# A change to a kernel

A Trainium2 kernel in raw Bass. Each change is traced through the code before it is run; then its result is given, and at the end why.

## The inputs

From the reference program:

~~~python
kernel_name = 'mk_seq_postln_d1_jaxref_r4_2717a1'
~~~

The reference program's inputs, by name, type and shape:

~~~text
L0_attn_x: float32 [16, 1024, 256]
L0_attn_Wq: float32 [256, 256]
L0_attn_bq: float32 [256]
L0_attn_Wk: float32 [256, 256]
L0_attn_bk: float32 [256]
L0_attn_Wv: float32 [256, 256]
L0_attn_bv: float32 [256]
L0_attn_Wo: float32 [256, 256]
L0_attn_bo: float32 [256]
L0_ffn_W1: float32 [1024, 256]
L0_ffn_b1: float32 [1024]
L0_ffn_W2: float32 [256, 1024]
L0_ffn_b2: float32 [256]
~~~

## The kernel

This version passes the check below. Parts that the changes do not touch are left out, as marked.

~~~python
import numpy as np
import concourse.bass as bass
from concourse import mybir
from contextlib import ExitStack
B, S, D = 16, 1024, 256
H, HD = 16, 16
F = 1024
P = 128
G = 4
HG = H // G
TQ = S // G
TL = TQ // P
TT = S // P
KC = D // P
FT = F // P
QH = 2
NQ = S // QH
STEPS = QH * TT
VW = HD + 1
PARTS = 2
TERMS = 3
ROWS = TERMS * HD
MROWS = 2
UPPER = P // 2
RING = 3
SC_BANKS = 2
MS_BANKS = 3
HALF = HG // 2
Q_PARTS = [0, 0, 1]
K_PARTS = [0, 1, 0]
# ... lines 31 to 39 stand in the diff
SPLIT_STEP = 14
SECOND_SPLIT_STEP = 5
RECIP_AT = (10, 3)
# ... lines 43 to 50 stand in the diff
    batch, quarter = (b + 1, g + 2) if g < 2 else (b + 2, g - 2)
    return [] if batch >= B else [(batch, quarter)]
def projected_next(b, g):
    return projected(b + (g + 1) // G, (g + 1) % G)[:1]
def jobs_at(b, g, step, tail):
    found = projected(b, g)
    jobs = [("tail", (b - 1, g), TAIL_JOBS[step])] if tail and step in TAIL_JOBS else []
    return jobs + [("proj", at, table[step]) for at, table in zip(found, PROJ_JOBS.get(len(found), [])) if step in table]
# ... lines 59 to 86 stand in the diff
END_STEPS = """new recip 0, new t3, old f0, new sum 0, old f1, new sum 1, new stats 0, old f2, new stats 1, new moments 0, old f3,
               old g0, old g1, old g2, old g3, new t4, after sum 0, after sum 1, after stats 0, after stats 1,
               after moments 0""".replace("\n", " ")
def end_steps():
    for quarter in range(G + 1):
        for step in END_STEPS.split(", "):
            kind, name = step.strip().split(" ", 1)
            at = quarter if kind == "new" else quarter - 1
            if 0 <= at < G:
                yield kind, at, name
def wait_used(engine, semaphore, count):
    if count > 0:
        engine.wait_ge(semaphore, count)
def build(nc, x, xt, wqk, bqk, wv, bvc, wo, bo, w1, b1, w2, b2, rope, ident, out):
# ... lines 101 to 105 left out
    AX = mybir.AxisListType
    qk_d = nc.dram_tensor("qk_parts", (B, 2, D, PARTS, S), fp32).ap()
# ... lines 108 to 115 stand in the diff
        def pb(name, shape):
            return ctx.enter_context(nc.psum_tensor(name, shape, fp32))
# ... lines 118 to 120 left out
        ones = sb("ones", [P, P])
        wqk_r = [sb(f"wqk_r{i}", [P, KC, 2, 2, P], fp32r) for i in range(2)]
        bqk_sb = sb("bqk_sb", [P, 2, 2])
        wv_r = [sb(f"wv_r{i}", [P, KC, D], fp32r) for i in range(2)]
        wo_sb = sb("wo_sb", [P, KC, D])
        w1_sb = sb("w1_sb", [P, KC, F], fp32r)
        w2_sb = sb("w2_sb", [P, FT, D], fp32r)
        b1_sb = sb("b1_sb", [P, FT])
        bvc_sb = sb("bvc_sb", [P, KC])
        bo_sb = sb("bo_sb", [P, D])
        b2_sb = sb("b2_sb", [P, D])
        cs_sb = sb("cs_sb", [P, 2, S])
# ... lines 133 to 144 left out
        parts = sb("parts", [P, 2, 2, PARTS, TQ], fp32r)
        v_st = sb("v_st", [P, G, TL, HG, VW])
        qa = [sb(f"qa{i}", [P, HALF, S], fp32r) for i in range(RING)]
# ... lines 148 to 151 left out
        mxp = [sb(f"mxp{i}", [P, 2, HG * TT]) for i in range(2)]
        mx = sb("mx", [P, HG * TT])
        mxt = sb("mxt", [P, HG * TT])
        neg = sb("neg", [P, HG * TT])
        nm = sb("nm", [P, MROWS, HG * TT], fp32r)
# ... lines 157 to 174 left out
        y2 = sb("y2", [P, TL, D])
# ... lines 176 to 181 left out
        sc = [pb(f"sc{i}", [P, NQ]) for i in range(SC_BANKS)]
        ms = [pb(f"ms{i}", [P, 512]) for i in range(MS_BANKS)]
        ob = pb("ob", [P, NQ])
        job = [pb(f"job{i}", [P, 512]) for i in range(2)]
        free_banks = sc + ms
        first_banks = {"e": job, "o": sc, "v": ms}
        first_x = [xt_sb, xn, xb, y]
        first_r = [xt_r] + [[part[:, 2 * n:2 * n + 2, :] for part in hid_r] for n in range(G - 1)]
        steady_rot = [rot[:, :, i, :] for i in range(2)]
        first_rot = [steady_rot, [part[:, :, :] for part in hid]] * 2
        first_parts = [parts, w1_sb[:, :, :].rearrange("p i (e a t) -> p i e a t", e=2, a=PARTS),
                       w2_sb[:, :, :].rearrange("p (i n) d -> p i (n d)", i=2).rearrange("p i (e a t) -> p i e a t", e=2, a=PARTS), parts]
        scratch = qa[2][:, :, :].rearrange("p h t -> p (h t)")
# ... lines 195 to 201 stand in the diff
            xn_loaded xb_done h1b_done y2_done stats2_done moments2_done var2_done rstd2_done centred res_done out_stored""".split()
        s = {n: sem(n) for n in names}
# ... lines 204 to 207 left out
        at_stored = [sem(f"at_stored{i}") for i in range(QH)]
        def upto(b, g, each, n):
            return b * (G * each) + (g * each + n)
# ... lines 211 to 218 left out
        def operand(ring, b, g, j, rows):
            base = j // HALF * UPPER
# ... lines 221 to 231 left out
        def rotate_even(wait, engine, b, g, into=steady_rot):
            cos, sin = table_of(g)
            wait_used(wait, s["roped"], upto(b, g, 2, 0))
            wait_used(wait, s["parts_done"], upto(b, g, 1, 0) if b else g - 1)
            wait.wait_ge(s["even_taken"], upto(b, g, 2, 2))
            engine.tensor_tensor(into[0], ev_sb[:, :, :], cos, ALU.mult).then_inc(s["products"], 1)
            engine.tensor_tensor(into[1], ev_sb[:, :, :], sin, ALU.mult).then_inc(s["products"], 1)
        def rotate_odd(wait, engine, b, g):
# ... lines 240 to 242 left out
            tt(os_[:, :, :], od_sb[:, :, :], sin, ALU.mult).then_inc(s["products"], 1)
            tt(oc[:, :, :], od_sb[:, :, :], cos, ALU.mult).then_inc(s["products"], 1)
        def add_products(wait, engine, b, g, into=steady_rot, out_=parts):
# ... lines 246 to 256 left out
            tt(into[1], into[1], oc[:, :, :], ALU.add).then_inc(s["roped"], 1)
        def split(wait, engine, b, g):
            tt = engine.tensor_tensor
            wait.wait_ge(s["roped"], upto(b, g, 2, 2))
            tt(parts[:, :, :, 1, :], rot[:, :, :, :], parts[:, :, :, 0, :], ALU.subtract).then_inc(s["parts_done"], 1)
        def split_first_parts(wait, engine, g):
            wait.wait_ge(s["roped"], 2 * g + 2)
            out_ = first_parts[g]
            for e in range(2):
                last = engine.tensor_tensor(out_[:, :, e, 1, :], first_rot[g][e], out_[:, :, e, 0, :], ALU.subtract)
            last.then_inc(s["parts_done"], 1)
        @block.sync
        def _(sp):
# ... lines 270 to 276 left out
            def proj_out(b, g):
# ... lines 278 to 280 left out
                sp.wait_ge(s["parts_done"], upto(b, g, 1, 1))
                for i in range(2):
                    sp.dma_start(
                        qk_d[b, i].rearrange("(p e) a t -> p (e a) t", e=2)[:, :, g * TQ:(g + 1) * TQ],
                        (parts if b else first_parts[g])[:, i].rearrange("p e a t -> p (e a) t").bitcast(fp32)
                    ).then_inc(s["parts_stored"] if b else first_stored[g], 16)
            def load_rows(b, g, tokens, loaded):
                for i, ring, order in ((1, ka, K_PARTS), (0, qa, Q_PARTS)):
                    rows = qk_d[b, i, g * HG * HD:(g + 1) * HG * HD].rearrange("(u h r) a t -> u a r h t", u=2, r=HD)
                    for half in range(2):
                        for n, a in enumerate(order):
                            base = half * UPPER + n * HD
                            sp.dma_start(ring[slot_of(b, g)][base:base + HD, :, tokens].bitcast(fp32), rows[half, a][:, :, tokens]
                                         ).then_inc(loaded, 16)
            def load_qk(b, g):
# ... lines 296 to 298 left out
                wait_used(sp, s["s2_ready"], upto(b, g, HG * STEPS, (1 - RING) * HG * STEPS))
                load_rows(b, g, slice(0, S), qk_loaded[slot_of(b, g)])
# ... lines 301 to 329 stand in the diff
            def tail_in(b, g):
                wait_used(sp, s["xb_done"], upto(b, g, 1, 0))
                sp.dma_start(xn[:, :, :], x[b, g * TQ:(g + 1) * TQ].rearrange("(t p) f -> p t f", p=P)
                             ).then_inc(s["xn_loaded"], 16)
            def attention_in(b, g):
                heads = at_d[b].rearrange("g (j c) s -> (g j) c s", c=P // HG)[:, :, g * TQ:(g + 1) * TQ]
                sp.wait_ge(at_stored[g // QH], upto(b, G, 16, 0))
                sp.dma_start(den[:, :], heads[:, HD, :].rearrange("h (t c) -> h t c", c=H * TQ // P)).then_inc(s["den_loaded"], 16)
                wait_used(sp, s["att_done"], upto(b, g, 1, 0))
                for c in range(KC):
                    sp.dma_start(ao[:, c, :], heads[c * H // KC:(c + 1) * H // KC, 0:HD, :]).then_inc(s["o_loaded"], 16)
# ... lines 341 to 343 left out
                for c in range(KC):
                    sp.dma_start(ar[:, c, :], rd_d[b, g, c * H // KC:(c + 1) * H // KC].unsqueeze(1).broadcast_to([H // KC, HD, TQ])
                                 ).then_inc(s["rd_loaded"], 16)
            def tail_out(b, g):
                sp.wait_ge(s["res_done"], upto(b, g, 1, 1))
                sp.dma_start(out[b, g * TQ:(g + 1) * TQ].rearrange("(t p) f -> p t f", p=P), y2[:, :, :]
                             ).then_inc(s["out_stored"], 16)
            def unit(b, g, tail, last, first, tail_before):
                proj = projected(b, g)
                if len(proj) > 1:
                    proj_in(*proj[1])
                if not (last and g >= 2):
                    load_qk(b + (g + 2) // G, (g + 2) % G)
                if not (first and g == 0):
                    store_attention(b + (g - 1) // G, (g - 1) % G, 1)
                if not (last and g == G - 1):
                    load_v(b + (g + 1) // G, (g + 1) % G)
                if tail if g else tail_before:
# ... lines 362 to 369 stand in the diff
                    proj_in(*at)
                store_attention(b, g, 0)
# ... lines 372 to 378 stand in the diff
                for g in range(G):
                    unit(b, g, tail, last, first, tail_before)
            first_in(0)
            sp.dma_start(wqk_raw.rearrange("p (c i e m) -> p c i e m", c=KC, i=2, e=2), wqk).then_inc(s["weights_loaded"], 16)
            sp.dma_start(bqk_sb[:, :, :], bqk).then_inc(s["weights_loaded"], 16)
            sp.dma_start(wv_raw.rearrange("p (c f) -> p c f", c=KC), wv.rearrange("(c p) f -> p c f", p=P)).then_inc(s["weights_loaded"], 16)
# ... lines 385 to 388 left out
            sp.dma_start(prob[0][:, :, :].rearrange("p h q -> p (h q)").rearrange("p (c f) -> p c f", c=KC),
# ... lines 390 to 392 left out
            sp.dma_start(id_sb[:, :], ident).then_inc(s["consts_loaded"], 16)
            sp.dma_start(wo_sb[:, :, :], wo.rearrange("(c p) f -> p c f", p=P)).then_inc(s["consts_loaded"], 16)
            sp.dma_start(bo_sb[:, :], bo.partition_broadcast(P)).then_inc(s["consts_loaded"], 16)
            sp.dma_start(b2_sb[:, :], b2.partition_broadcast(P)).then_inc(s["consts_loaded"], 16)
            sp.dma_start(b1_sb[:, :], b1).then_inc(s["consts_loaded"], 16)
            sp.dma_start(bvc_sb[:, :], bvc).then_inc(s["consts_loaded"], 16)
            for g in range(G):
                if g == 2:
                    proj_in(1, 0)
                elif g == G - 1:
# ... lines 403 to 405 left out
                    load_rows(0, 0, slice(0, NQ), s["first_rows"])
# ... lines 407 to 409 left out
            load_rows(0, 0, slice(NQ, S), qk_loaded[0])
# ... lines 411 to 417 stand in the diff
            for b in range(2, B - 2):
# ... lines 419 to 432 left out
        def _(pe):
# ... lines 434 to 542 left out
            def maximum(tiles):
                for b, g, at, n in tiles:
                    j, qt, kh = tile_of(n)
                    if at == 0:
                        pe.wait_ge(qk_loaded[slot_of(b, g)], loads_of(b, g))
                    wait_used(pe, s["s1_taken"], upto(b, g, NS1, at + 1 - MS_BANKS))
                    nc.tensor.matmul(ms[upto(b, g, NS1, at) % MS_BANKS][:, :], operand(qa, b, g, j, ROWS)[:, qt * P:(qt + 1) * P],
                                     operand(ka, b, g, j, ROWS)[:, kh * 512:(kh + 1) * 512], start=True, stop=True
                                     ).then_inc(s["s1_ready"], 1)
# ... lines 552 to 561 stand in the diff
                                 ).then_inc(s["s2_ready"], 1)
                maximum(tiles)
            def weigh(b, g, st_):
                qh, tt = st_ // TT, st_ % TT
# ... lines 566 to 569 left out
                pe.wait_ge(s["exp_done"], upto(b, g, HG * STEPS, HG * (st_ + 1)))
                if tt == 0:
                    wait_used(pe, s["o_taken"], upto(b, g, QH, qh))
                for j in range(HG):
                    last = nc.tensor.matmul(ob[32 * j:32 * j + VW, :], v_sb[g % 2][:, tt, j, :], prob[st_ % 2][:, j, :],
                                            start=(tt == 0), stop=(tt == TT - 1))
                last.then_inc(s["pv_done"], 1)
            def weigh_before(b, g, st_, first):
# ... lines 578 to 581 left out
            def run(job_, free):
# ... lines 583 to 585 left out
                if name[0] == "g":
                    part = int(name[1])
# ... lines 588 to 591 left out
            def batch(b, tail=True, last=False, first=False):
                free = [("bias_folded", 1), ("ternary_done", 2)] + ([("t6_taken", upto(b, 0, TL, -G * TL))] if tail else [])
                for g in range(G):
                    nxt = not (last and g == G - 1)
                    for st_ in range(STEPS):
                        jobs = jobs_at(b, g, st_, tail)
                        tiles = [maximum_tiles(b, g, 4 * st_ + n, last) for n in range(4)]
                        for j in range(HG):
                            scores(b, g, st_, j, tiles[j])
# ... lines 601 to 603 left out
                            if j == (3 if jobs else 1):
                                weigh_before(b, g, st_, first)
# ... lines 606 to 608 left out
            for g in range(G):
                for kind in ("e", "o", "v"):
                    frees[kind] = whole(proj_job, 0, g, kind, frees[kind], first_r[g], first_banks[kind])
            for name in ("even_taken", "odd_taken", "v_taken"):
                pe.wait_ge(s[name], 2 * G)
            pe.wait_ge(s["abs_summed"], 2)
# ... lines 615 to 634 stand in the diff
                batch(b)
            batch(B - 2)
            batch(B - 1, last=True)
            weigh(B - 1, G - 1, STEPS - 1)
            pe.wait_ge(s["exp_done"], B * G * HG * STEPS)
            pe.wait_ge(s["s1_taken"], B * G * NS1)
            pe.wait_ge(s["o_taken"], B * G * QH)
            frees = {job[0].name: [("t6_taken", upto(B - 1, 0, TL, 0))]}
            for kind, g, name in end_steps():
                if name[0] in "tfg" and name[1].isdigit():
                    bank = banks_of(name, True)[0].name
                    if name[0] == "g":
                        if name == "g3":
                            for phase in range(2):
                                frees[bank] = second_layer(B - 1, g, phase, range(FT), frees.get(bank, []) if phase == 0 else [], True)
                    elif name == "t4":
                        frees[bank] = tail_job(B - 1, g, name, 0, frees.get(bank, []), True)
# ... lines 652 to 654 left out
        def _(act):
# ... lines 656 to 658 left out
            def exps(b, g, st_, j):
                n = 4 * st_ + j
                act.wait_ge(s["s2_ready"], upto(b, g, HG * STEPS, n + 1))
                if j == 0 and not (b == 0 and g == 0 and st_ < 2):
                    act.wait_ge(s["pv_done"], upto(b, g, STEPS, st_ - 1))
                nc.scalar.activation(prob[st_ % 2][:, j, :], sc[upto(b, g, HG * STEPS, n) % SC_BANKS][:, :], ACT.Exp
                                     ).then_inc(s["exp_done"], 1)
            def take_outputs(b, g, qh):
                act.wait_ge(s["pv_done"], upto(b, g, STEPS, (qh + 1) * TT))
                wait_used(act, at_stored[qh], upto(b, g, 16, 0))
                nc.scalar.activation(at_st[qh][:, :], ob[:, :], ACT.Copy).then_inc(s["o_taken"], 1)
# ... lines 670 to 676 left out
            def proj_job(b, g, name, tiles=(0,), banks=job):
                if name == "v1":
# ... lines 679 to 684 left out
                    done.then_inc(s["v_taken"], len(tiles))
                elif name in ("e1", "o1"):
# ... lines 687 to 693 left out
                    done.then_inc(s[full + "_taken"], len(tiles))
# ... lines 695 to 760 left out
            act.wait_ge(s["consts_loaded"], 96)
            act.wait_ge(s["ternary_done"], 2)
            batch(0, tail=False, first=True)
# ... lines 764 to 769 left out
            for kind, g, name in end_steps():
                tail_job(B - 1, g, name, True)
        @block.vector
        def _(dve):
# ... lines 774 to 796 stand in the diff
                if tl:
                    dve.wait_ge(s["stats" + tag], upto(b, g, TL, tl))
# ... lines 799 to 803 left out
            def take_key_half(b, g, name):
                if name == "v1":
                    dve.wait_ge(s["v_ready"], upto(b, g, 1, 1))
                    wait_used(dve, s["v_stored"], upto(b, g, 16, 0))
                    nc.vector.tensor_copy(v_st[:, :, 1, :, 0:HD], job[1][:, TQ:TQ + D].rearrange("p (g h c) -> p g h c", g=G, h=HG)
                                          ).then_inc(s["v_taken"], 1)
                elif name in ("e1", "o1"):
# ... lines 811 to 830 left out
            def first_norm(b, g, step):
                if step is None:
                    return
                kind, tl = step.split()[0], int(step.split()[-1])
# ... lines 835 to 841 left out
            def second_norm(b, g, step, end=False):
                if step is None:
                    return
                kind, tl = step.split()[0], int(step.split()[-1])
                if kind == "sum":
                    wait_used(dve, s["out_stored"], upto(b, g, 16, 0))
                    add_residual(b, g, tl, "t6", "h1b_done", h1b, y2, banks_of("g3", end))
                elif kind == "stats":
                    statistics(b, g, tl, "t6_taken", y2, st2, "2_done")
                else:
                    moments_of(b, g, st2, mv2, "2_done")
            def batch(b, tail=True, last=False, tail_before=True):
                for g in range(G):
                    nxt = not (last and g == G - 1)
                    before = b - 1 + (g - 1) // G, (g - 1) % G
                    for st_ in range(STEPS):
                        for part in range(4):
                            maximum(maximum_tiles(b, g, 4 * st_ + part, last))
                            if tail if g else tail_before:
# ... lines 861 to 870 stand in the diff
                                second_norm(b - 1, g, SECOND_SUMS.get((st_, part)))
                            for stage, at, name in jobs_at(b, g, st_, tail):
                                if stage == "proj" and part == 1:
                                    take_key_half(*at, name)
# ... lines 875 to 881 stand in the diff
                    dve.wait_ge(s["s1_ready"], i + 1)
                    nc.vector.reduce_max(mxp[0][:, kh, j * TT + qt:j * TT + qt + 1], free_banks[i % len(free_banks)][:, :], AX.X).then_inc(s["s1_taken"], 1)
            nc.vector.memset(ob[:, :], 0.0).then_inc(s["ob_zero"], 1)
            nc.vector.memset(v_st[:, :, :, :, :].rearrange("p g t h c -> p (g t h c)"), 1.0)
            nc.vector.memset(ones[:, :], 1.0).then_inc(s["ones_set"], 1)
            for n, (w, raw) in enumerate(((wqk_r, wqk_raw), (wv_r, wv_raw))):
                high, low = (part[:, :, :, :, :].rearrange("p c i e m -> p (c i e m)") if n == 0 else
                             part[:, :, :].rearrange("p c f -> p (c f)") for part in w)
# ... lines 890 to 892 left out
            dve.wait_ge(s["rope_loaded"], 16)
            for g in range(G):
# ... lines 895 to 911 stand in the diff
                                    ).then_inc(s["thr_half"], 1)
            dve.wait_ge(s["thr_half"], 1)
            nc.vector.tensor_scalar(thr[:, 0, :], thr[:, 1, :], 0.5, None, ALU.mult).then_inc(s["thr_half"], 1)
            dve.wait_ge(s["thr_half"], 2)
            nc.vector.tensor_scalar(thr[:, 1, :], thr[:, 0, :], -1.0, None, ALU.mult).then_inc(s["thresholds_set"], 1)
            dve.wait_ge(s["thresholds_set"], 1)
            for i, w in enumerate((w1_sb, w2_sb)):
# ... lines 919 to 922 left out
                nc.vector.tensor_scalar(scratch, raw, thr[:, 1, i:i + 1], None, ALU.is_lt).then_inc(s["signs_done"], 1)
# ... lines 924 to 929 stand in the diff
                batch(b)
            batch(B - 2)
            batch(B - 1, last=True)
            for step in SECOND_NORM.values():
                second_norm(B - 2, G - 1, step)
            for kind, g, name in end_steps():
                if kind == "after":
                    second_norm(B - 1, g, name, True)
                elif name == "recip 0":
                    if g > 0:
                        invert(B - 1, g)
                elif kind == "old" and name[0] == "f":
                    take_hidden(B - 1, g, int(name[1]), banks_of(name, True)[1][:, 0:TQ])
                elif kind == "new" and name != "t4" and not name.startswith("t3"):
                    first_norm(B - 1, g, name)
        @block.gpsimd
        def _(pool):
            def add_bias(b, g, src_done, n, src, bias, dst, used, done):
                pool.wait_ge(s[src_done], n)
                wait_used(pool, s[used], upto(b, g, TL, 0))
                for tl in range(TL):
                    last = nc.gpsimd.tensor_tensor(dst[:, tl, :], src[:, tl, :], bias[:, :], ALU.add)
# ... lines 952 to 960 left out
            def sum_x(b, g):
                add_bias(b, g, "xn_loaded", upto(b, g, 16, 16), xn, bo_sb, xb, "t3_taken", "xb_done")
            def sum_h1(b, g):
                add_bias(b, g, "h1_done", upto(b, g, 1, 1), h1, b2_sb, h1b, "t6_taken", "h1b_done")
            def power(b, g, moments, var, dst, tag):
                pool.wait_ge(s["moments" + tag], upto(b, g, TL, TL))
# ... lines 967 to 982 stand in the diff
                    pool.wait_ge(s[f"f_{side}_taken"], upto(b, g, FT // 2, n + 1))
                two = slice(2 * n, 2 * n + 2)
# ... lines 985 to 994 left out
            def normalise(b, g):
                pool.wait_ge(s["o_loaded"], upto(b, g, KC * 16, KC * 16))
                pool.wait_ge(s["rd_loaded"], upto(b, g, KC * 16, KC * 16))
                wait_used(pool, s["t3_ready"], upto(b, g, 1, 0))
                nc.gpsimd.tensor_tensor(att_t[:, :, :], ao[:, :, :], ar[:, :, :], ALU.mult).then_inc(s["att_done"], 1)
            def finish_first_norm(b, g):
                power(b, g, mv, ve, rstd, "_done")
                pool.wait_ge(s["rstd_done"], upto(b, g, 1, 1))
                each = [P, TL, D]
                nc.gpsimd.tensor_tensor(h1[:, :, :], y[:, :, :], mv[:, :, 0:1].broadcast_to(each), ALU.subtract
                                        ).then_inc(s["h1_centred"], 1)
                pool.wait_ge(s["h1_centred"], upto(b, g, 1, 1))
                nc.gpsimd.tensor_tensor(h1[:, :, :], h1[:, :, :], rstd[:, :].unsqueeze(2).broadcast_to(each), ALU.mult
                                        ).then_inc(s["h1_done"], 1)
            def finish_second_norm(b, g):
                power(b, g, mv2, ve2, rstd2, "2_done")
                pool.wait_ge(s["rstd2_done"], upto(b, g, 1, 1))
                each = [P, TL, D]
                nc.gpsimd.tensor_tensor(y2[:, :, :], y2[:, :, :], mv2[:, :, 0:1].broadcast_to(each), ALU.subtract
                                        ).then_inc(s["centred"], 1)
                pool.wait_ge(s["centred"], upto(b, g, 1, 1))
                nc.gpsimd.tensor_tensor(y2[:, :, :], y2[:, :, :], rstd2[:, :].unsqueeze(2).broadcast_to(each), ALU.mult
                                        ).then_inc(s["res_done"], 1)
            def unit(b, g, tail, tail_before, last):
                proj = projected(b, g)
                if tail if g else tail_before:
# ... lines 1021 to 1033 stand in the diff
                    add_products(pool, nc.gpsimd, *at)
                for at in proj[1:]:
# ... lines 1036 to 1054 stand in the diff
                    split_x(*at)
                if prepared(b, g)[0] >= 0:
                    normalise(*prepared(b, g))
            def batch(b, tail=True, tail_before=True, last=False):
                for g in range(G):
                    unit(b, g, tail, tail_before, last)
# ... lines 1061 to 1064 left out
            for i in range(2 * RING):
                if i in (0, 2):
                    split_first(i)
                    split_first(i + 1)
                    pool.wait_ge(s["xt_low"], i + 2)
# ... lines 1070 to 1076 stand in the diff
            pool.wait_ge(s["consts_loaded"], 96)
            pool.wait_ge(s["rope_loaded"], 16)
            pool.wait_ge(s["powers_set"], 3)
            split_maxima(0, 0, 0)
            pool.wait_ge(s["bias_folded"], 1)
# ... lines 1082 to 1109 left out
def kernel(**inputs):
# ... lines 1111 to 1136 left out
    args = [nc.dram_tensor(n, v.shape, mybir.dt.from_np(v.dtype), kind="ExternalInput").ap() for n, v in arrays.items()]
    args.append(nc.dram_tensor("out", (B, S, D), mybir.dt.float32, kind="ExternalOutput").ap())
# ... lines 1139 to 1141 left out
~~~

## The check

Each version is built for the chip and then run in the instruction-level simulator with its race detector on. The run must end, and the outputs must be finite and agree with the reference within bounds. A version can fail by a data race, a semaphore race, a deadlock, NaN or inf, wrong values, a read of memory that it has not written, or a refusal by the build. The simulator fills memory that was never written with NaN and refuses most reads of bytes that still belong to an earlier tile.

## Change 1, to the kernel above

~~~diff
--- before.py
+++ after.py
@@ -31,9 +31,9 @@
 EPS = 1e-5
 Q_SCALE = HD ** -0.5
 NS1 = HG * TT * 2
-MAX_AHEAD = 5
-FIRST_HALF = NS1 // 2
-FIRST_STEPS = 4
+OWN_STEPS = 4
+HALF_TILES = NS1 // QH
+IN_WAIT = 12
 PROJ_JOBS = {1: [{2: "e0", 3: "e1", 4: "o0", 5: "o1", 6: "v0", 7: "v1"}],
              2: [{0: "e0", 1: "e1", 2: "o0", 3: "o1", 4: "v0", 5: "v1"}, {8: "e0", 9: "e1", 10: "o0", 11: "o1", 12: "v0", 13: "v1"}]}
 TAIL_JOBS = {0: "t3a", 1: "t3b", 6: "t4", 8: "f0", 9: "f1", 10: "f2", 11: "f3", 12: "g0", 13: "g1", 14: "g2", 15: "g3"}
@@ -43,8 +43,8 @@
 FIRST_NORM = {(1, 1): "sum 0", (1, 2): "sum 1", (2, 2): "stats 0", (4, 0): "stats 1", (4, 2): "moments 0"}
 SECOND_SUMS = {(15, 1): "sum 0", (15, 2): "sum 1"}
 SECOND_NORM = {(0, 1): "stats 0", (0, 3): "stats 1", (2, 0): "moments 0"}
-MAXIMA_AT = {(STEPS - MAX_AHEAD, 0): "combine", (STEPS - MAX_AHEAD, 1): "turn"}
-FIRST_MAXIMA_AT = {(FIRST_STEPS, 0): "combine", (FIRST_STEPS, 1): "turn"}
+MAXIMA_AT = {(OWN_STEPS, 0): "combine 1", (OWN_STEPS, 1): "turn 1",
+             (OWN_STEPS + TT, 0): "combine 0", (OWN_STEPS + TT, 1): "turn 0"}
 def projected(b, g):
     if b == 0 and g < 2:
         return [(1, 2 * g), (1, 2 * g + 1)]
@@ -59,28 +59,32 @@
 def prepared(b, g):
     return (b - (g < G - 1), (g + 1) % G)
 def maximum_tiles(b, g, n, last):
-    before = 4 * (STEPS - MAX_AHEAD)
-    if b == g == 0 and n < before:
-        return FIRST_TILES[n]
-    ahead = 1 if n < before else 2
-    if last and g + ahead >= G:
+    own = 4 * OWN_STEPS
+    if n < own:
+        if b == g == 0:
+            return FIRST_TILES[n]
+        return [(b, g, NS1 - own + n, NS1 - own + n)]
+    if last and g == G - 1:
         return []
-    at = (n + 4 * MAX_AHEAD) % (4 * STEPS)
-    return [(b + (g + ahead) // G, (g + ahead) % G, at, at)]
+    return [(b + (g + 1) // G, (g + 1) % G, n - own, n - own)]
 def in_first_unit():
-    parts = []
-    for unit, begin, slots in ((0, FIRST_HALF, 4 * FIRST_STEPS), (1, 0, 4 * (STEPS - MAX_AHEAD - FIRST_STEPS))):
-        at, each = begin, (NS1 - begin) // 2
-        for n in range(slots):
-            p = n // 4 * 2 + n % 2
-            tiles = []
-            for i in range(p * each // (slots // 2), (p + 1) * each // (slots // 2)):
-                tiles.append((0, unit, at, begin + 4 * (i // 2) + 2 * (n // 2 % 2) + i % 2))
-                at += 1
-            parts.append(tiles)
+    begin, at, parts = HALF_TILES + IN_WAIT, HALF_TILES + IN_WAIT, []
+    own = 4 * OWN_STEPS
+    for n in range(own):
+        tiles = []
+        for i in [begin + n] + ([begin + own + n % 4] if n % 4 == n // 4 else []):
+            tiles.append((0, 0, at, i))
+            at += 1
+        parts.append(tiles)
     return parts
 FIRST_TILES = in_first_unit()
-FIRST_ORDER = [*range(0, FIRST_HALF, 2), *range(1, FIRST_HALF, 2)]
+FIRST_ORDER = [*range(0, HALF_TILES, 2), *range(1, HALF_TILES, 2)]
+def maxima_of(b, g, part):
+    if part is None:
+        return None
+    kind, qh = part.split()[0], int(part.split()[1])
+    ahead = 1 - qh
+    return kind, b + (g + ahead) // G, (g + ahead) % G, qh
 def tile_of(n):
     k, upper = n // 4, n % 4 < 2
     return HALF * upper + k // (TT // 2) % HALF, k // TT * (TT // 2) + k % (TT // 2), n % 2
@@ -108,8 +112,7 @@
     v_d = nc.dram_tensor("v_ones", (B, G, P, TT * HG * VW), fp32).ap()
     at_d = nc.dram_tensor("attention", (B, G, P, S), fp32).ap()
     rd_d = nc.dram_tensor("reciprocals", (B, G, H, TQ), fp32).ap()
-    m_d = nc.dram_tensor("maxima", (B, G, MROWS, HG * S), fp32).ap()
-    first_m_d = nc.dram_tensor("first_maxima", (MROWS, HG * S), fp32).ap()
+    m_d = nc.dram_tensor("maxima", (B, G, QH, MROWS, HG * S), fp32).ap()
     with ExitStack() as ctx:
         def sb(name, shape, dt=fp32):
             return ctx.enter_context(nc.sbuf_tensor(name, shape, dt))
@@ -195,7 +198,7 @@
         names = """weights_loaded weights_high weights_low xt_high xt_low rope_loaded bias_scaled bias_spread bias_ready bias_folded consts_loaded w1_loaded w2_loaded abs_summed sums_ready thresholds_set thr_half signs_done ternary_done
             ones_set halves_done rows_set powers_set xt_loaded v_half even_ready even_taken odd_ready odd_taken v_ready v_taken roped products
             rotated parts_done parts_stored v_stored
-            first_rows first_m_stored first_m_loaded mx_cleared m_stored m_loaded s1_ready s1_taken max_done mx_turned negated high_done mx_taken
+            first_rows mx_cleared m_stored m_loaded s1_ready s1_taken max_done mx_turned negated high_done mx_taken
             s2_ready exp_done pv_done o_taken ob_zero
             o_loaded den_loaded recip_done rd_stored rd_loaded att_done t3_ready t3_taken y_done stats_done moments_done
             var_done rstd_done h1_centred h1_done t4_ready t4_taken split_high split_low f_ready f_even_taken f_odd_taken hid_high hid_low t6_ready t6_taken
@@ -301,29 +304,18 @@
             def load_v(b, g):
                 sp.dma_start(v_sb[g % 2][:, :, :, :].rearrange("p t h c -> p (t h c)"), v_d[b, g]
                              ).then_inc(v_loaded[g % 2], 16)
-            def move_maxima(b, g):
-                sp.wait_ge(s["mx_taken"], upto(b, g, 1, 2))
+            def move_maxima(b, g, qh):
+                sp.wait_ge(s["mx_taken"], upto(b, g, QH, qh + 1))
                 for m in range(MROWS):
-                    sp.dma_start(m_d[b, g, m].rearrange("(r q c) -> q r c", q=P // 32, c=32), nm[:, m, :].bitcast(fp32)
+                    sp.dma_start(m_d[b, g, qh, m].rearrange("(r q c) -> q r c", q=P // 32, c=32), nm[:, m, :].bitcast(fp32)
                                  ).then_inc(s["m_stored"], 16)
-                sp.wait_ge(s["m_stored"], upto(b, g, 32, 32))
-                queries = slice(0 if b or g else NQ, S)
+                sp.wait_ge(s["m_stored"], upto(b, g, QH * 32, (qh + 1) * 32))
+                queries = slice(qh * NQ, (qh + 1) * NQ)
                 for half in range(2):
                     base = half * UPPER + ROWS
                     sp.dma_start(qa[slot_of(b, g)][base:base + MROWS, :, queries].bitcast(fp32),
-                                 m_d[b, g][:, half * HALF * S:(half + 1) * HALF * S].rearrange("m (h t) -> m h t", t=S)[:, :, queries]
+                                 m_d[b, g, qh][:, half * HALF * S:(half + 1) * HALF * S].rearrange("m (h t) -> m h t", t=S)[:, :, queries]
                                  ).then_inc(s["m_loaded"], 16)
-            def move_first_maxima():
-                sp.wait_ge(s["mx_taken"], 1)
-                for m in range(MROWS):
-                    sp.dma_start(first_m_d[m].rearrange("(r q c) -> q r c", q=P // 32, c=32), nm[:, m, :].bitcast(fp32)
-                                 ).then_inc(s["first_m_stored"], 16)
-                sp.wait_ge(s["first_m_stored"], 32)
-                for half in range(2):
-                    base = half * UPPER + ROWS
-                    sp.dma_start(qa[0][base:base + MROWS, :, 0:NQ].bitcast(fp32),
-                                 first_m_d[:, half * HALF * S:(half + 1) * HALF * S].rearrange("m (h t) -> m h t", t=S)[:, :, 0:NQ]
-                                 ).then_inc(s["first_m_loaded"], 16)
             def store_attention(b, g, qh):
                 sp.wait_ge(s["o_taken"], upto(b, g, QH, qh + 1))
                 sp.dma_start(at_d[b, g, :, qh * NQ:(qh + 1) * NQ], at_st[qh][:, :]).then_inc(at_stored[qh], 16)
@@ -362,8 +354,7 @@
                     tail_out(b - 1 + (g - 1) // G, (g - 1) % G)
                 if prepared(b, g)[0] >= 0:
                     tail_in(*prepared(b, g))
-                if first and g == 0:
-                    move_maxima(b, g)
+                move_maxima(b, g, 1)
                 if len(proj) > 1:
                     proj_out(*proj[0])
                 for at in projected_next(b, g):
@@ -372,7 +363,7 @@
                 if prepared(b, g)[0] >= 0:
                     attention_in(*prepared(b, g))
                 if not (last and g == G - 1):
-                    move_maxima(b + (g + 1) // G, (g + 1) % G)
+                    move_maxima(b + (g + 1) // G, (g + 1) % G, 0)
                 for at in proj[-1:]:
                     proj_out(*at)
             def batch(b, tail=True, last=False, first=False, tail_before=True):
@@ -411,7 +402,7 @@
             sp.wait_ge(s["v_stored"], 16 * G)
             load_v(0, 0)
             load_qk(0, 1)
-            move_first_maxima()
+            move_maxima(0, 0, 0)
             sp.wait_ge(s["ternary_done"], 2)
             batch(0, tail=False, first=True, tail_before=False)
             batch(1, tail_before=False)
@@ -552,10 +543,8 @@
             def scores(b, g, st_, j, tiles):
                 qh, tt = st_ // TT, st_ % TT
                 n = 4 * st_ + j
-                if b == g == n == 0:
-                    pe.wait_ge(s["first_m_loaded"], 32)
-                elif n == (0 if b or g else HG * TT):
-                    pe.wait_ge(s["m_loaded"], upto(b, g, 32, 32))
+                if n % (HG * TT) == 0:
+                    pe.wait_ge(s["m_loaded"], upto(b, g, QH * 32, (qh + 1) * 32))
                 wait_used(pe, s["exp_done"], upto(b, g, HG * STEPS, n + 1 - SC_BANKS))
                 nc.tensor.matmul(sc[upto(b, g, HG * STEPS, n) % SC_BANKS][:, :], operand(ka, b, g, j, ROWS + MROWS)[:, tt * P:(tt + 1) * P],
                                  operand(qa, b, g, j, ROWS + MROWS)[:, qh * NQ:(qh + 1) * NQ], start=True, stop=True
@@ -615,20 +604,21 @@
             nc.tensor.matmul(job[0][:, 0:2], ones[:, :], asum[:, :], start=True, stop=True).then_inc(s["sums_ready"], 1)
             pe.wait_ge(s["first_rows"], 16 * QK_DMAS)
             for i, n in enumerate(FIRST_ORDER):
-                if i == FIRST_HALF // 2:
-                    pe.wait_ge(s["consts_loaded"], 96)
-                    pe.wait_ge(s["bias_spread"], KC)
-                    for c in range(KC):
-                        last = nc.tensor.matmul(job[1][:, 0:D], y2[:, c, 0:P], wo_sb[:, c, :], start=(c == 0), stop=(c == KC - 1))
-                    last.then_inc(s["bias_ready"], 1)
+                if i == HALF_TILES // 2:
                     pe.wait_ge(qk_loaded[0], loads_of(0, 0))
                 wait_used(pe, s["s1_taken"], i + 1 - len(free_banks))
                 j, qt, kh = tile_of(n)
                 nc.tensor.matmul(free_banks[i % len(free_banks)][:, :], operand(qa, 0, 0, j, ROWS)[:, qt * P:(qt + 1) * P],
                                  operand(ka, 0, 0, j, ROWS)[:, kh * 512:(kh + 1) * 512], start=True, stop=True
                                  ).then_inc(s["s1_ready"], 1)
-            pe.wait_ge(s["s1_taken"], FIRST_HALF)
+            pe.wait_ge(s["consts_loaded"], 96)
+            pe.wait_ge(s["bias_spread"], KC)
+            for c in range(KC):
+                last = nc.tensor.matmul(job[1][:, 0:D], y2[:, c, 0:P], wo_sb[:, c, :], start=(c == 0), stop=(c == KC - 1))
+            last.then_inc(s["bias_ready"], 1)
+            pe.wait_ge(s["s1_taken"], HALF_TILES)
             pe.wait_ge(s["rows_set"], 2 * RING)
+            maximum([(0, 0, n, n) for n in range(HALF_TILES, HALF_TILES + IN_WAIT)])
             batch(0, tail=False, first=True)
             batch(1)
             for b in range(2, B - 2):
@@ -774,23 +764,22 @@
             def maximum(tiles):
                 for b, g, at, n in tiles:
                     j, qt, kh = tile_of(n)
-                    if at == 0:
-                        wait_used(dve, s["max_done"], upto(b, g, 1, 0))
-                    elif b == g == 0 and at == FIRST_HALF:
-                        dve.wait_ge(s["max_done"], 1)
+                    if at % HALF_TILES == 0:
+                        wait_used(dve, s["max_done"], upto(b, g, QH, at // HALF_TILES + 1 - 2 * QH))
                     dve.wait_ge(s["s1_ready"], upto(b, g, NS1, at + 1))
                     nc.vector.reduce_max(mxp[(b * G + g) % 2][:, kh, j * TT + qt:j * TT + qt + 1], ms[upto(b, g, NS1, at) % MS_BANKS][:, :], AX.X
                                          ).then_inc(s["s1_taken"], 1)
-            def combine(b, g, seen=NS1, turn=1):
-                dve.wait_ge(s["s1_taken"], upto(b, g, NS1, seen))
-                wait_used(dve, s["mx_turned"], upto(b, g, 1, turn))
-                nc.vector.reduce_max(mx[:, :], mxp[(b * G + g) % 2][:, :, :].rearrange("p k n -> p n k"), AX.X).then_inc(s["max_done"], 1)
-            def take_maxima(b, g, part, seen=NS1, turn=1):
-                if part == "combine":
-                    combine(b, g, seen, turn)
-                elif part == "turn":
-                    dve.wait_ge(s["max_done"], upto(b, g, 1, turn + 1))
-                    wait_used(dve, s["mx_taken"], upto(b, g, 1, turn))
+            def take_maxima(kind, b, g, qh):
+                tiles = slice(qh * TT // QH, (qh + 1) * TT // QH)
+                if kind == "combine":
+                    dve.wait_ge(s["s1_taken"], upto(b, g, NS1, (qh + 1) * HALF_TILES))
+                    wait_used(dve, s["mx_turned"], upto(b, g, QH, qh))
+                    nc.vector.reduce_max(mx[:, :].rearrange("p (j t) -> p j t", t=TT)[:, :, tiles],
+                                         mxp[(b * G + g) % 2][:, :, :].rearrange("p k (j t) -> p j t k", t=TT)[:, :, tiles, :],
+                                         AX.X).then_inc(s["max_done"], 1)
+                else:
+                    dve.wait_ge(s["max_done"], upto(b, g, QH, qh + 1))
+                    wait_used(dve, s["mx_taken"], upto(b, g, QH, qh))
                     nc.vector.transpose(mxt[:, :], mx[:, :]).then_inc(s["mx_turned"], 1)
             def statistics(b, g, tl, src_done, src, stats, tag):
                 dve.wait_ge(s[src_done], upto(b, g, TL, tl + 1))
@@ -861,10 +850,9 @@
                                 second_norm(*before, SECOND_NORM.get((st_, part)))
                             if tail:
                                 first_norm(b - 1, g, FIRST_NORM.get((st_, part)))
-                            if b == g == 0:
-                                take_maxima(b, g, FIRST_MAXIMA_AT.get((st_, part)))
-                            if nxt:
-                                take_maxima(b + (g + 1) // G, (g + 1) % G, MAXIMA_AT.get((st_, part)))
+                            chain = maxima_of(b, g, MAXIMA_AT.get((st_, part)))
+                            if chain and (nxt or chain[3] == 1):
+                                take_maxima(*chain)
                             if (st_, part) == RECIP_AT and prepared(b, g)[0] >= 0:
                                 invert(*prepared(b, g))
                             if tail:
@@ -875,7 +863,7 @@
                                 elif name in ("f1", "f3") and part in (1, 2):
                                     p = part - 1
                                     take_hidden(*at, int(name[1]) - 1 + p, job[1][:, p * TQ:(p + 1) * TQ])
-            nc.vector.memset(mxp[0][:, :, :], 0.0).then_inc(s["mx_cleared"], 1)
+            nc.vector.memset(mx[:, :], 0.0).then_inc(s["mx_cleared"], 1)
             def first_maxima(begin, end):
                 for i in range(begin, end):
                     j, qt, kh = tile_of(FIRST_ORDER[i])
@@ -895,17 +883,8 @@
                 rotate_even(dve, nc.vector, 0, g, first_rot[g])
                 rotate_odd(dve, nc.vector, 0, g)
                 add_products(dve, nc.vector, 0, g, first_rot[g], first_parts[g])
-            dve.wait_ge(s["mx_cleared"], 1)
-            first_maxima(0, FIRST_HALF // 2)
-            dve.wait_ge(s["consts_loaded"], 96)
-            for c in range(KC):
-                nc.vector.tensor_scalar(y2[:, c, 0:P], ones[:, :], bvc_sb[:, c:c + 1], None, ALU.mult
-                                        ).then_inc(s["bias_spread"], 1)
-            dve.wait_ge(s["bias_ready"], 1)
-            nc.vector.tensor_tensor(bo_sb[:, :], job[1][:, 0:D], bo_sb[:, :], ALU.add).then_inc(s["bias_folded"], 1)
-            first_maxima(FIRST_HALF // 2, FIRST_HALF)
-            for part in MAXIMA_AT.values():
-                take_maxima(0, 0, part, FIRST_HALF, 0)
+            dve.wait_ge(s["parts_done"], G - 1)
+            split_first_parts(dve, nc.vector, G - 1)
             dve.wait_ge(s["abs_summed"], 2)
             dve.wait_ge(s["sums_ready"], 1)
             nc.vector.tensor_scalar(thr[:, 1, :], job[0][:, 0:2], 1.0 / (D * F), EPS, ALU.mult, ALU.add
@@ -924,6 +903,17 @@
                 dve.wait_ge(s["signs_done"], i + 1)
                 nc.vector.scalar_tensor_tensor(out=w[:, :, :].rearrange("p c f -> p (c f)"), in0=raw, scalar=thr[:, 0, i:i + 1], in1=scratch,
                                                op0=ALU.is_gt, op1=ALU.subtract).then_inc(s["ternary_done"], 1)
+            first_maxima(0, HALF_TILES)
+            dve.wait_ge(s["mx_cleared"], 1)
+            for kind in ("combine", "turn"):
+                take_maxima(kind, 0, 0, 0)
+            dve.wait_ge(s["consts_loaded"], 96)
+            for c in range(KC):
+                nc.vector.tensor_scalar(y2[:, c, 0:P], ones[:, :], bvc_sb[:, c:c + 1], None, ALU.mult
+                                        ).then_inc(s["bias_spread"], 1)
+            maximum([(0, 0, n, n) for n in range(HALF_TILES, HALF_TILES + IN_WAIT)])
+            dve.wait_ge(s["bias_ready"], 1)
+            nc.vector.tensor_tensor(bo_sb[:, :], job[1][:, 0:D], bo_sb[:, :], ALU.add).then_inc(s["bias_folded"], 1)
             batch(0, tail=False, tail_before=False)
             batch(1, tail_before=False)
             for b in range(2, B - 2):
@@ -967,16 +957,13 @@
                 nc.gpsimd.tensor_tensor(var[:, :], moments[:, :, 1], eps_sb[:, :], ALU.add).then_inc(s["var" + tag], 1)
                 pool.wait_ge(s["var" + tag], upto(b, g, 1, 1))
                 nc.gpsimd.tensor_tensor(dst[:, :], var[:, :], half_sb[:, :], ALU.pow).then_inc(s["rstd" + tag], 1)
-            def split_maxima(b, g, turn=1):
-                pool.wait_ge(s["mx_turned"], upto(b, g, 1, turn + 1))
+            def split_maxima(b, g, qh):
+                pool.wait_ge(s["mx_turned"], upto(b, g, QH, qh + 1))
                 nc.gpsimd.tensor_tensor(neg[:, :], zeros[:, :], mxt[:, :], ALU.subtract).then_inc(s["negated"], 1)
-                pool.wait_ge(s["negated"], upto(b, g, 1, turn + 1))
-                if b == g == 0 and turn:
-                    pool.wait_ge(s["first_m_stored"], 32)
-                else:
-                    wait_used(pool, s["m_stored"], upto(b, g, 32, 0))
+                pool.wait_ge(s["negated"], upto(b, g, QH, qh + 1))
+                wait_used(pool, s["m_stored"], upto(b, g, QH * 32, qh * 32))
                 nc.gpsimd.tensor_copy(nm[:, 0, :], neg[:, :]).then_inc(s["high_done"], 1)
-                pool.wait_ge(s["high_done"], upto(b, g, 1, turn + 1))
+                pool.wait_ge(s["high_done"], upto(b, g, QH, qh + 1))
                 nc.gpsimd.tensor_tensor(nm[:, 1, :], neg[:, :], nm[:, 0, :], ALU.subtract).then_inc(s["mx_taken"], 1)
             def split_hidden(b, g, n):
                 for side in ("even", "odd"):
@@ -1021,13 +1008,12 @@
                     finish_second_norm(b - 1 + (g - 1) // G, (g - 1) % G)
                 for at in proj[:1]:
                     rotate_even(pool, nc.gpsimd, *at)
+                split_maxima(b, g, 1)
                 if tail:
                     finish_first_norm(b - 1, g)
                     sum_h1(b - 1, g)
                 for at in proj[:1]:
                     rotate_odd(pool, nc.gpsimd, *at)
-                if b == g == 0:
-                    split_maxima(b, g)
                 if tail:
                     split_first_norm(b - 1, g)
                 for at in proj[:1]:
@@ -1036,19 +1022,19 @@
                     split_x(*at)
                     split(pool, nc.gpsimd, *proj[0])
                     rotate_even(pool, nc.gpsimd, *at)
-                    split_maxima(b + (g + 1) // G, (g + 1) % G)
                     rotate_odd(pool, nc.gpsimd, *at)
+                    split_maxima(b + (g + 1) // G, (g + 1) % G, 0)
                     add_products(pool, nc.gpsimd, *at)
                 if tail:
                     split_hidden(b - 1, g, 0)
                     split_hidden(b - 1, g, 1)
                 if prepared(b, g)[0] >= 0:
                     sum_x(*prepared(b, g))
-                if not (last and g == G - 1) and len(proj) < 2:
-                    split_maxima(b + (g + 1) // G, (g + 1) % G)
                 if tail:
                     split_hidden(b - 1, g, 2)
                     split_hidden(b - 1, g, 3)
+                if not (last and g == G - 1) and len(proj) < 2:
+                    split_maxima(b + (g + 1) // G, (g + 1) % G, 0)
                 for at in proj[-1:]:
                     split(pool, nc.gpsimd, *at)
                 for at in projected_next(b, g):
@@ -1070,7 +1056,7 @@
                 base = i % 2 * UPPER
                 nc.gpsimd.memset(ka[i // 2][base + ROWS - HD:base + UPPER, :, :].bitcast(fp32), 1.0).then_inc(s["rows_set"], 1)
                 pool.wait_ge(s["rows_set"], i + 1)
-            for g in range(G):
+            for g in range(G - 1):
                 split_first_parts(pool, nc.gpsimd, g)
             split_x(1, 0)
             pool.wait_ge(s["xt_low"], G + 1)
~~~

### Trace

1. The hunks in order.
   - Constants: `OWN_STEPS` 4, `HALF_TILES` 32 and `IN_WAIT` 12 replace the look-ahead. `MAXIMA_AT` now holds four entries, for half 1 and half 0.
   - Tile tables: `maximum_tiles`, `in_first_unit`, `FIRST_ORDER`, and the new `maxima_of`.
   - DRAM: `m_d` gains a `QH` axis and `first_m_d` goes. Semaphores: `first_m_stored` and `first_m_loaded` go.
   - SP: `move_maxima` takes `qh` and is called twice per unit.
   - PE: the `m_loaded` wait sits at n=0 and n=32. The bias matmul follows the first maxima, and 12 maxima run before the batch.
   - DVE: waits in `maximum`, half-width combines on `mx`, `mx` cleared in place of `mxp[0]`, and a reordered start-up that includes `split_first_parts` for g=3.
   - Pool: `split_maxima` takes `qh` and moves; its first-parts loop loses g=3.

2. Does every tile appear once? HG=4 and TT=8, so NS1=64. In a steady unit, n=0..15 gives own tiles 48..63 and n=16..63 gives the next unit's 0..47, so the next unit resumes at 48. In the first unit, 0..31 come from `FIRST_ORDER` and 32..43 from the `IN_WAIT` call. The list starts at 44, with 16 slots plus extras where `n % 4 == n // 4` (n=0, 5, 10, 15). These give i=44..59 and 60..63, and `at` runs 44..63. The last unit stops at n=15. Closed.

3. Do tiles 0..31 fill half 0? `tile_of` has k=0..7, so qt=k%4 is 0..3, j takes all four values and kh both: 2·2·4·2=32 distinct places. Tiles 32..63 give qt 4..7. Combine's slice `qh * TT // QH` is 0..3 or 4..7, so every `mxp` element it reads has been written, and the lost memset of `mxp[0]` is not needed.

4. Is a stale or unwritten `mx` column transposed? The transpose takes all 32 columns. Before combine 0 of unit 0, `nc.vector.memset(mx[:, :], 0.0)` supplies zeros, and `mx_cleared` is awaited. Later the other half holds an earlier finite result. Its rows reach `m_d`, but the load takes only `slice(qh * NQ, (qh + 1) * NQ)`. Half 0 is queries 0..511, which is qt 0..3. Closed.

5. Counts of the chain, with u the unit index: the order is (u,0), (u,1), (u+1,0). Combine (u,qh) waits for `mx_turned` 2u+qh, meaning all earlier transposes. Turn waits for `max_done` 2u+qh+1 and `mx_taken` 2u+qh. Pool waits for `mx_turned` 2u+qh+1, and before writing `nm` for `m_stored` 64u+32qh. Reuse of `neg` is covered, since `mx_turned` of the next pass implies `mx_taken` of the previous one. Every wait names an exact predecessor.

6. Reuse of `mxp[u % 2]`: at=0 waits for `max_done` 2u-3, which is combine (u-2,0). At=32 waits for 2u-2, combine (u-2,1). Those combines read exactly the columns that are overwritten. New tiles of half 1 written during combine (u,0) touch qt 4..7 while it reads qt 0..3, which are disjoint elements.

7. Does combine see its inputs? Combine 1 at (4,0) follows n=16; tiles 48..63 were issued at n=0..15, and the wait is for `s1_taken` 64u+64. Combine 0 at (12,0) follows n=48, which is the next unit's at=32, so its 32 tiles were issued. The Trainium skill's VectorE page warns that the DRAIN does not make a same-engine read-after-write safe; here `dve.wait_ge(s["s1_taken"], ...)` and the `max_done` wait supply the semaphores.

8. Could two m_loaded batches mix? Each half adds 2·16=32. The (u,1) DMAs need combine 1, hence PE's tiles 48..63, which come after PE's n=0 score waited for 64u+32. The (u+1,0) DMAs need at=31, at n=47, after the n=32 score waited for 64u+64. The DMA page's hazard of two in-flight transfers sharing a semaphore does not arise.

9. Does the late `qa` write collide with scores? `move_maxima(b, g, 1)` writes columns 512..1023 of the two maxima rows while PE reads columns 0..511. Maximum matmuls read only `ROWS` rows. The slot's old reader, unit u-3, was fenced by `load_qk` on `s2_ready`.

10. Circular wait in a unit? For half 1, pool first runs `finish_second_norm` (moments at DVE (2,0)) and `rotate_even` (e1 at step 3, or 1 with two projections), then awaits turn 1 at (4,1). SP before it needs the previous unit's outputs and `res_done`, produced by that same earlier pool work. PE needs the data at step 8. For half 0, pool first needs hidden halves from step 11, or o1 at step 11; turn 0 comes at (12,1). SP's `attention_in` needs the reciprocal at (10,3). PE needs it at the next n=0. No edge points backwards.

11. Start-up order. DVE: ternary, `first_maxima`, combine, turn, bias spread, 12 maxima, fold. PE: 32 maxima, bias matmul, 12 maxima. PE's bias matmul waits for `bias_spread`, which DVE reaches after consuming all 32; then DVE's maxima wait on PE, which has moved on. `s1_taken` 32 precedes `sc` and `ms` reuse; `job[1]` is held for the batch by `bias_folded`. Keys 512..1023 are covered by the `qk_loaded[0]` wait at i=16, which also covers queries for tiles 32..43. SP awaits neither before its own loads.

12. `split_first_parts(dve, ..., G - 1)`: does `parts_done` mix increments? DVE waits for 3 before adding the fourth, and pool's next `rotate_even(1,0)` waits for 4. The `roped` 8 wait covers the inputs. SP's `proj_out(0,3)` waits for 4.

13. Ternary now writes `w1_sb` and `w2_sb` before `first_maxima`, which formerly implied by way of the loads that the stores from those buffers had finished. Lines 919 to 922, where a wait on `first_stored` would stand, are left out, so this cannot be settled. `scratch` is `qa[2]`, loaded only after SP's `ternary_done` wait.

14. Legality: the combine input is partition plus j, t, k, the output partition plus j, t. That fits the SBUF page's four-dimensional operand form, reducing the last dimension.

15. No printed line yields a fault. The riskiest access is the early ternary write over `first_parts` storage, whose guard is unseen. Among the printed ones it is the half-row load into a live `qa` slot, closed by the disjoint `queries` slice and the n=32 `m_loaded` wait. The forecast is a pass.

Verdict before the run: it passes the check (chance of passing: 77 in 100).

### Result

The version passed the check. It also gave the right result on a Trainium2 chip.

## Why change 1 passed

A near version failed with a semaphore race:

~~~text
SemaphoreRace: DVE (I-52326) increments semaphore 134:parts_done from 3 to 4 and is not ordered after SP (I-83)'s wait for it >= 3, which can be met by Pool (I-65009) (incremented it to 3) and also by this update: on hardware the wait may pass after either.
~~~

From that version to this one:

~~~diff
--- before.py
+++ after.py
@@ -884,4 +884,5 @@
                 rotate_odd(dve, nc.vector, 0, g)
                 add_products(dve, nc.vector, 0, g, first_rot[g], first_parts[g])
+            dve.wait_ge(s["parts_done"], G - 1)
             split_first_parts(dve, nc.vector, G - 1)
             dve.wait_ge(s["abs_summed"], 2)
~~~

The easiest place to break was `parts_done` at start-up, because the fourth first split moves to DVE while Pool's loop becomes `range(G - 1)`. Pool still supplies increments one to three and DVE the fourth. SP's `proj_out(0, 2)` waits for `upto(0, 2, 1, 1)`, which is 3, and then stores `first_parts[2]`.

Without the added line, DVE's strongest earlier printed wait on the count is in `rotate_even`: `g - 1`, which is 2 at g=3. Its own `roped` wait of 8 covers only the inputs. DVE's increment could therefore be the one that brings the count to 3 while Pool's split of `first_parts[2]` is unfinished. The near version's message says this: SP's wait for 3 "can be met by Pool (I-65009)" and "also by this update" of DVE (I-52326).

`dve.wait_ge(s["parts_done"], G - 1)` makes DVE see 3, which only Pool's three splits can produce, before it issues the increment to 4. SP's wait for 3 then has one meaning. The rule behind the message: an increment that a wait does not count must be ordered after that wait or after the increments that the wait counts. The early store is what the missing line would allow on a chip; not run.

The trace in hindsight. The forecast was right. Step 12 decided it: it quotes the moved split, asks whether `parts_done` mixes increments, and closes with DVE's wait for 3 before the fourth. It names SP's wait for 4 in `proj_out(0,3)` but not the wait for 3 in `proj_out(0, 2)`, the one the near version's message concerns. Step 15 ranks other accesses as riskiest and leaves this one out.

Recounted: tiles 44..63 in the first unit, `max_done` 2u-3 and 2u-2, `m_loaded` 64u+32 and 64u+64, `roped` 8.

Step 13 rested on left-out lines: a guard on the early ternary write over `first_parts` storage. The pass and the chip's right result show no failure there, though the guard itself stays unprinted.

To carry over. When a change moves one of several increments of a shared semaphore to another engine, check every wait on an intermediate count: if the wait does not count the moved increment, that increment must be ordered after the wait or after the increments that the wait counts.
